# A change to a kernel

A Trainium2 kernel in Tile for eight cores. Each change is traced through the code before it is run; then its result is given, and at the end why.

## The inputs

From the reference program:

~~~python
kernel_name = 'mk_hybrid_d1_jaxref_r8_65cbdb'
~~~

The reference program's inputs, by name, type and shape, before any split over the cores:

~~~text
L0_attn_a_x: bfloat16 [2, 1024, 128]
L0_attn_a_W_qk: bfloat16 [128, 2048]
L0_attn_a_W_out: bfloat16 [1024, 128]
L0_attn_b_W_in: bfloat16 [128, 512]
L0_attn_b_b_in: bfloat16 [512]
L0_attn_b_conv_w: bfloat16 [256, 3]
L0_attn_b_conv_b: bfloat16 [256]
L0_attn_b_W_dt: bfloat16 [256, 64]
L0_attn_b_b_dt: bfloat16 [64]
L0_attn_b_W_B: bfloat16 [256, 64]
L0_attn_b_b_B: bfloat16 [64]
L0_attn_b_W_C: bfloat16 [256, 64]
L0_attn_b_b_C: bfloat16 [64]
L0_attn_b_W_si: bfloat16 [64, 256]
L0_attn_b_b_si: bfloat16 [256]
L0_attn_b_D: bfloat16 [256]
L0_attn_b_W_out: bfloat16 [256, 128]
L0_attn_b_b_out: bfloat16 [128]
L0_ffn_gate_w: bfloat16 [128, 16]
L0_ffn_gate_b: bfloat16 [16]
L0_ffn_shared_wg: bfloat16 [128, 64]
L0_ffn_shared_wu: bfloat16 [128, 64]
L0_ffn_shared_wd: bfloat16 [64, 128]
L0_ffn_experts_wg: bfloat16 [16, 128, 64]
L0_ffn_experts_wu: bfloat16 [16, 128, 64]
L0_ffn_experts_wd: bfloat16 [16, 64, 128]
~~~

## The kernel

This version passes the check below. Parts that the changes do not touch are left out, as marked.

~~~python
import contextlib
import concourse.bass as bass
from concourse import mybir
from concourse.expressions import smax
BF = mybir.dt.bfloat16
F32 = mybir.dt.float32
ACT = mybir.ActivationFunctionType
OP = mybir.AluOpType
PSUM = bass.MemoryType.PSUM
ENG = mybir.EngineType
ORDERED = {ENG.PE, ENG.Activation, ENG.DVE, ENG.Pool}
def input_shard_spec():
    return {"L0_attn_a_x": ("hbm", None, None)}
EPS = 1e-5
def stats_tile(nc, pool, n, name):
    st = pool.tile([128, n, 9], F32, name=name)
    nc.gpsimd.memset(st[:, :, 6:8], 0.0)
    nc.gpsimd.memset(st[:, :, 8:9], 128 * EPS)
    return st
def rsqrt(nc, out, var, half):
    nc.gpsimd.tensor_tensor(out=out, in0=var, in1=half, op=OP.pow)
class LayerNorm:
    def __init__(self, nc, pool, x, half, st, name):
        self.nc, self.x, self.half, self.st = nc, x, half, st
        self.mv = pool.tile([128, 2, 2], F32, name="lnmv" + name)
        self.rs = pool.tile([128, 2], F32, name="lnrs" + name)
    def stats(self, k):
        self.nc.vector.bn_stats(out=self.st[:, k, 0:6], in_=self.x[:, k, :])
    def scale(self, k):
        self.nc.vector.bn_aggr(out=self.mv[:, k, :], in_=self.st[:, k, :])
        rsqrt(self.nc, self.rs[:, k:k + 1], self.mv[:, k, 1:2], self.half[:, 0:1])
    def produced(self):
        for k in range(2):
            self.stats(k)
            self.scale(k)
    def apply(self, out, tiles=(0, 1)):
        for t in tiles:
            self.nc.vector.tensor_scalar(out=out[:, t, :], in0=self.x[:, t, :], scalar1=self.mv[:, t, 0:1], scalar2=self.rs[:, t:t + 1], op0=OP.subtract, op1=OP.mult)
def warm_pe(nc, warm, bank, n):
    for k in range(n):
        nc.tensor.matmul(bank, lhsT=warm[:, 0:128], rhs=warm[:], start=True, stop=True)
def kernel(tc, ins, outs):
    nc = tc.nc
    x = ins["L0_attn_a_x"]
    out = outs[0]
    W = {k.replace("L0_attn_a_", "a_").replace("L0_attn_b_", "b_").replace("L0_ffn_", "f_"): (v[:, :, :] if len(v.shape) == 3 else v[:, :] if len(v.shape) == 2 else v[:]) for k, v in ins.items()}
    es = contextlib.ExitStack()
    with es:
        cp = es.enter_context(tc.tile_pool(name="const", bufs=1))
        wk = es.enter_context(tc.tile_pool(name="work", bufs=2))
        hs = nc.sync.partition_id()
        js = hs // 2
        xk = cp.tile([128, 8, 128], BF, name="xk")
        xs = x[0].rearrange("(kb p) c -> p kb c", p=128)
        nc.sync.dma_start(out=xk[:, 0:4, :], in_=xs[:, 0:4, :])
        nc.scalar.dma_start(out=xk[:, 4:8, :], in_=xs[:, 4:8, :])
        wqk = cp.tile([128, 1024], BF, name="wqk")
        nc.scalar.dma_start(out=wqk[:, 512:1024], in_=W["a_W_qk"][:, 1024:1536])
        nc.scalar.dma_start(out=wqk[:, 0:128], in_=W["a_W_qk"][:, 0:128])
        xo = cp.tile([128, 2, 128], BF, name="xo")
        xv = x[0].rearrange("(i m) c -> i m c", m=128)[:, bass.ds(js * 32, 32), :].rearrange("i (r t) c -> i r (t c)", t=2)
        nc.sync.dma_start(out=xo[:].rearrange("p t c -> p (t c)"), in_=xv)
        nc.sync.dma_start(out=wqk[:, 128:512], in_=W["a_W_qk"][:, 128:512])
        wown = cp.tile([128, 192], BF, name="wown")
        nc.sync.dma_start(out=wown[:, 0:128].rearrange("p (u o d) -> p u o d", u=2, o=1), in_=W["a_W_qk"][:, 1024:2048].rearrange("p (u h d) -> p u h d", u=2, h=8)[:, :, bass.ds(hs, 1), :])
        nc.sync.dma_start(out=wown[:, 128:192], in_=W["a_W_qk"][:, bass.ds(hs * 64 + 512, 64)])
        woown = cp.tile([128, 128], BF, name="woown")
        for u in range(2):
            nc.sync.dma_start(out=woown[64 * u:64 * u + 64, :], in_=W["a_W_out"][bass.ds(hs * 64 + 512 * u, 64), :])
        def load(name, shape, src):
            t = cp.tile(shape, BF, name=name)
            nc.sync.dma_start(out=t[:], in_=src)
            return t
        win = load("win", [128, 512], W["b_W_in"])
        cwb = cp.tile([128, 256, 3], BF, name="cwb")
        nc.sync.dma_start(out=cwb[:], in_=W["b_conv_w"].rearrange("i k -> (i k)").partition_broadcast(128).rearrange("p (i k) -> p i k", k=3))
        binr = load("binr", [1, 256], W["b_b_in"][0:256].rearrange("(o i) -> o i", o=1))
        convb, bing, binm, Dc, bsi = (load(n, [128, 2], s.rearrange("(h p) -> p h", p=128)) for n, s in (
            ("convb", W["b_conv_b"]), ("bing", W["b_b_in"][256:512]), ("binm", W["b_b_in"][0:256]), ("Dc", W["b_D"]), ("bsi", W["b_b_si"])))
        cw = load("cw", [128, 2, 3], W["b_conv_w"].rearrange("(h p) k -> p h k", p=128))
        bdt = cp.tile([128, 1], BF, name="bdt")
        bBr = load("bBr", [1, 64], W["b_b_B"].rearrange("(o i) -> o i", o=1))
        bCr = cp.tile([128, 128], BF, name="bCr")
        nc.gpsimd.memset(bCr[:], 0.0)
        wB = load("wB", [128, 2, 64], W["b_W_B"].rearrange("(h p) s -> p h s", p=128))
        wdt, wC = (cp.tile([128, 2, 128], BF, name="w" + n) for n in ("dt", "C"))
        for k in range(2):
            c = slice(64 * k, 64 * k + 64)
            nc.sync.dma_start(out=bdt[c, :], in_=W["b_b_dt"].rearrange("(p o) -> p o", o=1))
            nc.sync.dma_start(out=bCr[0:1, c], in_=W["b_b_C"].rearrange("(o i) -> o i", o=1))
            for dst, n in ((wdt, "dt"), (wC, "C")):
                nc.sync.dma_start(out=dst[:, :, c], in_=W["b_W_" + n].rearrange("(h p) s -> p h s", p=128))
        wsi = load("wsi", [64, 256], W["b_W_si"])
        wob = load("wob", [128, 2, 128], W["b_W_out"].rearrange("(h p) o -> p h o", p=128))
        bob = load("bob", [128, 128], W["b_b_out"].partition_broadcast(128))
        gw = load("gw", [128, 16], W["f_gate_w"])
        gbias = load("gbias", [128, 16], W["f_gate_b"].partition_broadcast(128))
        swg, swu, swd = (cp.tile([128, 128], BF, name=n) for n in ("swg", "swu", "swd"))
        for v in (swg[:, 64:128], swu[:, 64:128], swd[64:128, :]):
            nc.gpsimd.memset(v, 0.0)
        nc.sync.dma_start(out=swg[:, 0:64], in_=W["f_shared_wg"])
        nc.sync.dma_start(out=swu[:, 0:64], in_=W["f_shared_wu"])
        nc.sync.dma_start(out=swd[0:64, :], in_=W["f_shared_wd"])
        ewg = load("ewg", [128, 16, 64], W["f_experts_wg"].rearrange("e d i -> d e i"))
        ewu = load("ewu", [128, 16, 64], W["f_experts_wu"].rearrange("e d i -> d e i"))
        ewd = load("ewd", [128, 8, 128], W["f_experts_wd"].rearrange("(p e) i o -> (e i) p o", e=2))
        hal = cp.tile([128, 8, 16], BF, name="hal")
        allc = cp.tile([64, 2, 8, 8], F32, name="allc")
        every = cp.tile([64, 4096], BF, name="every")
        with tc.manual_schedule(engines=ORDERED):
            pid = nc.vector.partition_id()
            jv = pid // 2
            bv = pid % 2
            warm = cp.tile([128, 512], BF, name="warm")
            nc.vector.memset(warm[:], 0.0)
            ident = cp.tile([128, 128], BF, name="ident")
            nc.gpsimd.memset(ident[:], 0.0)
            nc.gpsimd.affine_select(out=ident[:], in_=ident[:], compare_op=OP.not_equal, fill=1.0, base=0, pattern=[[-1, 128]], channel_multiplier=1)
            half = cp.tile([128, 4], F32, name="half")
            nc.gpsimd.memset(half[:], -0.5)
            xn = cp.tile([128, 8, 128], BF, name="xn")
            nc.gpsimd.memset(xn[:, :, 0:1], 1.0)
            cmat = cp.tile([128, 128], BF, name="cmat")
            nc.vector.tensor_copy(out=cmat[:], in_=ident[:])
            nc.vector.memset(cmat[0:1, :], -1.0)
            nc.vector.memset(cmat[0:1, 0:1], 0.0)
            mfull = cp.tile([128, 128], BF, name="mfull")
            nc.gpsimd.memset(mfull[:], 1.0)
            nc.gpsimd.affine_select(out=mfull[:], in_=mfull[:], compare_op=OP.is_ge, fill=0.0, base=0, pattern=[[1, 128]], channel_multiplier=-1)
            st = stats_tile(nc, cp, 14, "st")
            mask = cp.tile([128, 2, 2, 16], BF, name="mask")
            def make_mask():
                for k in range(2):
                    nc.vector.tensor_copy(out=mask[:, k, :, :], in_=mfull[:, bass.ds(jv * 32, 32)].rearrange("p (r t) -> p t r", t=2))
            identf = cp.tile([128, 128], F32, name="identf")
            gwc = cp.tile([128, 16], F32, name="gwc")
            sel = cp.tile([128, 8, 128], BF, name="sel")
            G = cp.tile([128, 2, 128], BF, name="G")
            own = cp.tile([128, 3, 130], BF, name="own")
            nc.gpsimd.memset(own[:, :, 128:130], 0.0)
            nc.gpsimd.memset(own[0:1, 1:3, 128:129], 1.0)
            shared = cp.tile([128, 8, 3, 130], BF, name="shared")
            nc.gpsimd.memset(sel[:], 0.0)
            sv = sel[:].rearrange("k p (f i) -> k (p f) i", f=2)
            nc.gpsimd.affine_select(out=sv, in_=sv, compare_op=OP.not_equal, fill=1.0, base=0, pattern=[[-1, 16], [0, 64]], channel_multiplier=1)
            def late_constants():
                nc.gpsimd.tensor_copy(out=identf[:], in_=ident[:])
                nc.gpsimd.memset(G[:], 0.0)
            prep = dict(win=win, cwb=cwb, binr=binr, convb=convb, bing=bing, binm=binm, Dc=Dc, bsi=bsi, cw=cw, bdt=bdt, bBr=bBr, bCr=bCr,
                        wdt=wdt, wB=wB, wC=wC, wsi=wsi, wob=wob, bob=bob, ident=ident, half=half, warm=warm)
            x1, x2, x3 = (cp.tile([128, 2, 128], F32, name="x" + n) for n in "123")
            ln1, ln2, ln3 = (LayerNorm(nc, cp, v, half, st[:, 8 + 2 * k:10 + 2 * k, :], str(k)) for k, v in enumerate((x1, x2, x3)))
            prep_steps, taps = ssm_prep(tc, cp, prep, jv, bv)
            side = {2 + k: [f] for k, f in enumerate(prep_steps)}
            ffnw = (gwc, gbias, swg, swu, swd, ewg, ewu, ewd, ident, identf, sel, G, half, warm)
            x4 = cp.tile([128, 2, 128], BF, name="x4")
            with tc.collective(replica_groups=[list(range(8))], shared_outs=[shared[:], hal[:], allc[:], every[:]], sems=4) as cc:
                def gather(k, dst, src, pattern="R p f -> S p R f", **sizes):
                    inc = cc.remote_dma_broadcast_einops(dst[:], src, remote_sem=cc.sems[k], repeat=pattern, **sizes)
                    cc.wait_inc(cc.sems[k], inc, acquire=[dst[:]])
                def share():
                    f = lambda v: v.rearrange("p u c -> p (u c)") if len(v.shape) == 3 else v.rearrange("p r u c -> p r (u c)")
                    inc = cc.remote_dma_broadcast_einops(f(shared[:]), f(own[:]), remote_sem=cc.sems[3], repeat="R p f -> S p R f")
                    cc.wait_inc(cc.sems[3], inc, acquire=[shared[:]])
                attention(tc, cp, wk, xk, xn, wqk, (wown, woown, own, shared, share), ident, cmat, mask, warm, xo, x1, jv, half, make_mask, side, identf, gw, gwc, ln1, st, late_constants)
                ffn(tc, ln1, x2, ln2, ffnw, "f1", taps)
                def gather_states(s):
                    inc = 0
                    for k in range(2):
                        inc += cc.remote_dma_broadcast_einops(allc[:, k, :, :], s[64 * k:64 * k + 64, :], remote_sem=cc.sems[1], repeat="R p f -> S p R f")
                    cc.wait_inc(cc.sems[1], inc, acquire=[allc[:]])
                ssm(tc, ln2, x3, ln3, prep, lambda s: gather(0, hal, s), gather_states, hal, allc)
                ffn(tc, ln3, x4, None, ffnw, "f2")
                gather(2, every, x4[:].rearrange("p t c -> p (t c)"), "R (i r) f -> S (i R) (r f)", sizes=dict(i=8, r=16, f=256))
            ov = out.rearrange("b (q m) c -> b q (m c)", m=32)
            for b in range(2):
                (nc.sync, nc.scalar)[b].dma_start(out=ov[b], in_=every[b::2, :])
def attention(tc, cp, wk, xk, xn, wqk, sharing, ident, cmat, mask, warm, xo, x1, jv, half, make_mask, side, identf, gw, gwc, ln, st, late_constants):
    nc = tc.nc
    xnT = cp.tile([128, 1024], BF, name="xnT")
    wown, woown, own, shared, share = sharing
    wqT = cp.tile([128, 4, 128], BF, name="wqT")
    wkT = cp.tile([128, 4, 128], BF, name="wkT")
    A = cp.tile([128, 8, 128], BF, name="A")
    def query_key(h):
        return A[:, h, :] if h < 8 else shared[:, h - 8, 0, 0:128]
    def key_output(h):
        return shared[:, h % 8, 2 - h // 8, 0:129]
    qA = cp.tile([128, 8, 8, 2, 32], BF, name="qA")
    xq = cp.tile([128, 8, 2, 16], BF, name="xq")
    with tc.tile_pool(name="sp", bufs=4, space=PSUM) as sp, \
            tc.tile_pool(name="up", bufs=2, space=PSUM) as up, \
            tc.tile_pool(name="ptp", bufs=6) as ptp, \
            tc.tile_pool(name="usp", bufs=3) as usp, \
            tc.tile_pool(name="rcp", bufs=4) as rcp:
        def bank(dt=F32):
            return sp.tile([128, 512] if dt == F32 else [128, 1024], dt, name="S")
        copies = {"a": nc.scalar.copy, "v": nc.vector.tensor_copy}
        def wt(dst, off, blocks, eng):
            wp = bank()
            n = len(blocks)
            for k, g in enumerate(blocks):
                nc.tensor.matmul(wp[:, 128 * k:128 * k + 128], lhsT=wqk[:, off + 128 * g:off + 128 * g + 128], rhs=cmat[:], start=True, stop=True)
            copies[eng](out=dst[:, blocks[0]:blocks[0] + n, :], in_=wp[:, 0:128 * n].rearrange("p (a b) -> p a b", b=128))
        def prod(dst, lhs, rhs, heads, eng):
            wp = up.tile([128, 2, 129], F32, name="Z")[:].rearrange("p a b -> p (a b)")
            for k, h in enumerate(heads):
                r = slice(64 * (h % 2), 64 * (h % 2) + 64)
                nc.tensor.matmul(wp[:, 128 * k:128 * k + 128], lhsT=lhs[r, h // 2, :], rhs=rhs[r, h // 2, :], start=True, stop=True)
            copies[eng](out=dst[:, heads[0]:heads[-1] + 1:2, 0:128], in_=wp[:, 0:128 * len(heads)].rearrange("p (a b) -> p a b", b=128))
        own_sq = wk.tile([128, 1], F32, name="own_sq")
        def own_products():
# ... lines 213 to 215 left out
            wT = wk.tile([128, 2, 128], BF, name="wT")
            nc.scalar.copy(out=wT[:], in_=wp[:, 0:256].rearrange("p (a b) -> p a b", b=128))
            yield
            wp = bank()
            up, lo = slice(64, 128), slice(0, 64)
            nc.tensor.matmul(wp[:, 0:128], lhsT=wT[up, 1, :], rhs=wT[up, 0, :], start=True, stop=True)
            nc.tensor.matmul(wp[:, 128:256], lhsT=wT[up, 0, :], rhs=woown[up, :], start=True, stop=True)
# ... lines 223 to 227 left out
            sq = wk.tile([128, 4, 128], BF, name="sq")
            nc.scalar.activation(out=sq[:, 0, :], in_=own[:, 0, 0:128], func=ACT.Square, accum_out=own_sq[:])
            yield
            nc.vector.tensor_copy(out=own[:, 0, 128:129], in_=own_sq[:])
            share()
            yield
        def queries(p, eng):
            qp = bank()
            for k in range(2):
                nc.tensor.matmul(qp[:, 256 * k:256 * k + 256], lhsT=query_key(2 * p + k), rhs=xq[:].rearrange("p i t r -> p (i t r)"), start=True, stop=True)
            copies[eng](out=qA[:, p, :, :, :].rearrange("p i h q -> p h i q"), in_=qp[:].rearrange("p (h i q) -> p h i q", h=2, i=8))
        def first_queries():
            for k, eng in ((0, "v"), (1, "a")):
                qp = bank()
                nc.tensor.matmul(qp[:, 0:256], lhsT=A[:, k, :], rhs=xq[:].rearrange("p i t r -> p (i t r)"), start=True, stop=True)
                copies[eng](out=qA[:, 0, :, k, :], in_=qp[:, 0:256].rearrange("p (i q) -> p i q", i=8))
        wps = up.tile([128, 512], F32, name="U")
        def dummies(n):
            for k in range(n):
                nc.tensor.matmul(wps[:], lhsT=warm[:, 0:128], rhs=warm[:], start=True, stop=True)
        dummies(6)
        mv = wk.tile([128, 10, 2], F32, name="kmv")
        rs = wk.tile([128, 10], F32, name="krs")
        xqn = wk.tile([128, 2, 128], BF, name="xqn")
        def stats(ks):
            for k in ks:
                nc.vector.bn_stats(out=st[:, k, 0:6], in_=xk[:, k, :] if k < 8 else xo[:, k - 8, :])
        def aggregate(ks):
            for k in ks:
                nc.vector.bn_aggr(out=mv[:, k, :], in_=st[:, k, :])
            rsqrt(nc, rs[:, ks[0]:ks[-1] + 1], mv[:, ks[0]:ks[-1] + 1, 1], half[:, 0:len(ks)])
        def normalize(ks):
            for k in ks:
                out, src = (xn[:, k, 1:128], xk[:, k, 1:128]) if k < 8 else (xqn[:, k - 8, :], xo[:, k - 8, :])
                nc.vector.tensor_scalar(out=out, in0=src, scalar1=mv[:, k, 0:1], scalar2=rs[:, k:k + 1], op0=OP.subtract, op1=OP.mult)
        def trans(ks, eng):
            tp = bank(BF)
            n = 128 * len(ks)
            for k, c in enumerate(ks):
                nc.tensor.transpose(out=tp[:, 128 * k:128 * k + 128], in_=xn[:, c, :], identity=ident[:])
            copies[eng](out=xnT[:, 128 * ks[0]:128 * ks[0] + n], in_=tp[:, 0:n])
        def trans_own():
            tp = bank(BF)
            for t in range(2):
                nc.tensor.transpose(out=tp[:, 128 * t:128 * t + 128], in_=xqn[:, t, :], identity=ident[:])
            nc.scalar.copy(out=xq[:].rearrange("p i t r -> p t i r"), in_=tp[:, 0:256].rearrange("p (t i r) -> p t i r", t=2, r=16))
# ... lines 274 to 304 left out
        S, P, U, UZ = {}, {}, {}, {}
        usl = cp.tile([128, 4, 8, 16], BF, name="usl")
        def score(b):
# ... lines 308 to 314 left out
            P[b] = ptp.tile([128, 512], BF, name="P")
            nc.scalar.activation(out=P[b][:, 0:o], in_=S[b][:, 0:o], func=ACT.Exp, scale=0.125)
            m64 = mask[:].rearrange("p k t r -> p (k t r)")
            if len(kbs) == 1:
                nc.gpsimd.tensor_tensor(out=P[b][:, 0:64], in0=P[b][:, 0:64], in1=m64, op=OP.mult)
            else:
                n = 512 - 64 * kbs[0]
                d = P[b][:, 0:2 * n].rearrange("p (a c) -> p a c", c=n)[:, :, 0:64]
                nc.gpsimd.tensor_tensor(out=d, in0=d, in1=m64.unsqueeze(1).to_broadcast([128, 2, 64]), op=OP.mult)
        def values(b):
            p, kbs = blocks[b]
            if kbs[0] == 0:
                U[p] = up.tile([128, 512], F32, name="U")
            o = 0
            for kb in kbs:
                n = 512 - 64 * kb
                nc.tensor.matmul(U[p][:, 64 * kb:512], lhsT=xn[:, kb, :], rhs=P[b][:, o:o + n], start=(kb == 0), stop=(kb == 4), skip_group_check=True)
                o += n
            if kbs[0] == 4:
                us = usl if p == 7 else usp.tile([128, 4, 8, 16], BF, name="us")
                (nc.scalar.copy if p == 7 else nc.vector.tensor_copy)(out=us[:].rearrange("p a i r -> p i a r"), in_=U[p][:].rearrange("p (i a r) -> p i a r", i=8, a=4))
                UZ[p] = us
        def project(p, k):
            normalized_output(UZ[p], k, key_output(2 * p + k), xo if p + k == 0 else x1)
        def normalized_output(us, k, bh, acc, arm=False):
            zt = bank()[:, 0:258].rearrange("p (t c) -> p t c", t=2) if arm else up.tile([128, 2, 129], F32, name="Z")
            for t in range(2):
                nc.tensor.matmul(zt[:, t, :], lhsT=us[:, 2 * k + t, :, :].rearrange("p i r -> p (i r)"), rhs=bh, start=True, stop=True)
            rc = rcp.tile([128, 2], F32, name="rc")
            nc.vector.reciprocal(out=rc[:], in_=zt[:, :, 128])
            for t in range(2):
                nc.vector.scalar_tensor_tensor(out=x1[:, t, :], in0=zt[:, t, 0:128], scalar=rc[:, t:t + 1], in1=acc[:, t, :], op0=OP.mult, op1=OP.add)
# ... lines 347 to 354 left out
        score(2)
        extra = {0: [lambda: queries(1, "v")], 1: [lambda: prod(A, wqT, wkT, (4, 6), "v")], 2: [lambda: prod(A, wqT, wkT, (5, 7), "a")]}
        for p in range(2, 8):
            extra.setdefault(5 * p - 7, []).append(lambda p=p: queries(p, "vavaaa"[p - 2]))
        for b, fs in side.items():
            extra.setdefault(b, []).extend(fs)
        flag = {}
        def norm_squares(g):
            sq = wk.tile([128, 4, 128], BF, name="sq")
            nc.scalar.activation(out=sq[:], in_=A[:, 4 * g:4 * g + 4, :], func=ACT.Square, accum_out=tr[:, g:g + 1])
        def norm_flag():
            one = bank()
            nc.tensor.matmul(one[0:1, 0:10], lhsT=onesf[:], rhs=tr[:], start=True, stop=True)
            total = wk.tile([1, 1], F32, name="total")
            nc.vector.reduce_sum(out=total[:], in_=one[0:1, 0:10], axis=mybir.AxisListType.X)
            flag["fi"] = wk.tile([1, 1], mybir.dt.int32, name="fi")
            nc.vector.tensor_scalar(out=flag["fi"][:], in0=total[:], scalar1=16.0, scalar2=None, op0=OP.is_le)
        def norm_load():
            flag["v"] = nc.values_load(flag["fi"][:], engines=list(ORDERED) + [ENG.SP], min_val=0, max_val=1)
        def centred_router():
            rc = bank()
            nc.tensor.matmul(rc[:, 0:16], lhsT=c128[:], rhs=gwf[:], start=True, stop=True)
            nc.vector.tensor_copy(out=gwc[:], in_=rc[:, 0:16])
        tr = wk.tile([128, 10], F32, name="tr")
        onesf = wk.tile([128, 1], F32, name="onesf")
        nc.gpsimd.memset(onesf[:], 1.0)
        c128 = wk.tile([128, 128], F32, name="c128")
        gwf = wk.tile([128, 16], F32, name="gwf")
        for g in range(2):
            extra.setdefault((16, 21)[g], []).append(lambda g=g: norm_squares(g))
        extra.setdefault(21, []).append(lambda: nc.vector.tensor_copy(out=tr[:, 2:10], in_=shared[:, :, 0, 128]))
        extra.setdefault(29, []).append(norm_flag)
        extra.setdefault(20, []).append(lambda: nc.vector.tensor_scalar(out=c128[:], in0=identf[:], scalar1=1.0 / 128, scalar2=None, op0=OP.subtract))
        extra.setdefault(17, []).append(lambda: nc.vector.tensor_copy(out=gwf[:], in_=gw[:]))
        extra.setdefault(25, []).append(centred_router)
        extra.setdefault(35, []).append(norm_load)
# ... lines 391 to 400 left out
        wb = up.tile([128, 512], F32, name="U")
        warm_pe(nc, warm, wb[:], 3)
        def with_maxima():
            kidx = cp.tile([128, 1024], F32, name="kidx")
            nc.gpsimd.iota(kidx[:], pattern=[[1, 1024]], base=0, channel_multiplier=0, allow_small_or_imprecise_dtypes=True)
            trow = cp.tile([1, 2, 8, 16], F32, name="trow")
            nc.vector.tensor_copy(out=trow[:].rearrange("p t i r -> p i t r"), in_=kidx[0:1, :].rearrange("p (i m) -> p i m", m=128)[:, :, bass.ds(jv * 32, 32)].rearrange("p i (r t) -> p i t r", t=2))
            later = cp.tile([128, 2, 1024], F32, name="later")
            for t in range(2):
                tk = bank()
                nc.tensor.matmul(tk[:, 0:1], lhsT=trow[:, t, :, :].rearrange("p i r -> p (i r)"), rhs=onesf[0:1, :], start=True, stop=True)
                tok = rcp.tile([128, 1], F32, name="tok")
                nc.vector.tensor_scalar(out=tok[:], in0=tk[:, 0:1], scalar1=0.5, scalar2=None, op0=OP.add)
                nc.vector.tensor_scalar(out=later[:, t, :], in0=kidx[:], scalar1=tok[:], scalar2=-1e30, op0=OP.is_gt, op1=OP.mult)
            ceil = cp.tile([128, 64], BF, name="ceil")
            nc.vector.tensor_scalar(out=ceil[:], in0=mask[:].rearrange("p k t r -> p (k t r)"), scalar1=3e38, scalar2=None, op0=OP.mult)
            Bx = cp.tile([128, 16, 130], BF, name="Bx")
# ... lines 418 to 423 left out
            with tc.For_i(0, 8, 1) as p:
                bp = ptp.tile([128, 2, 130], BF, name="bp")
# ... lines 426 to 428 left out
                qp = ptp.tile([128, 8, 2, 32], BF, name="qp")
                nc.vector.tensor_copy(out=qp[:], in_=qA[:, bass.ds(p, 1), :, :, :].rearrange("p o i h q -> p (o i) h q"))
                for k in range(2):
                    for t in range(2):
                        qc = ptp.tile([128, 8, 16], BF, name="qc")
                        nc.vector.tensor_copy(out=qc[:], in_=qp[:, :, k, 16 * t:16 * t + 16])
                        ms = ptp.tile([128, 1024], F32, name="ms")
# ... lines 436 to 439 left out
                        m = rcp.tile([128, 1], BF, name="m")
# ... lines 441 to 444 left out
                Up = up.tile([128, 512], F32, name="U")
                for kb in range(8):
# ... lines 447 to 449 left out
                    pb = ptp.tile([128, 512], BF, name="P")
                    nc.scalar.activation(out=pb[:, 0:n], in_=sb[:, 0:n], func=ACT.Exp, scale=0.125)
                    nc.vector.tensor_tensor(out=pb[:, 0:64], in0=pb[:, 0:64], in1=ceil[:], op=OP.min)
                    nc.tensor.matmul(Up[:, 64 * kb:512], lhsT=xn[:, kb, :], rhs=pb[:, 0:n], start=(kb == 0), stop=(kb == 7), skip_group_check=True)
                nc.scalar.copy(out=usl[:].rearrange("p a i r -> p i a r"), in_=Up[:].rearrange("p (i a r) -> p i a r", i=8, a=4))
        with tc.If(flag["v"] < 1):
            with_maxima()
        nc.scalar.activation(out=onesf[0:1, 0:1], in_=usl[0:1, 0, 0, 0:1], func=ACT.Silu)
        zt, rc = {}, {}
        for k in range(2):
# ... lines 460 to 463 left out
        for k in range(2):
            rc[k] = rcp.tile([128, 2], F32, name="rc")
# ... lines 466 to 470 left out
def ffn(tc, ln, xout, ln_next, weights, name, beside=()):
    nc, xin, mv, rs = tc.nc, ln.x, ln.mv, ln.rs
    gwc, gbias, swg, swu, swd, ewg, ewu, ewd, ident, identf, sel, G, half, warm = weights
    with tc.tile_pool(name=name + "s", bufs=1, reuse_waits="tile") as fp, \
            tc.tile_pool(name=name + "w", bufs=4, reuse_waits="tile") as fw, \
            tc.tile_pool(name=name + "p", bufs=7, space=PSUM, reuse_waits="tile") as ps, \
            tc.tile_pool(name=name + "q", bufs=1, space=PSUM, reuse_waits="tile") as ps1:
        def bank():
            return ps.tile([128, 512], F32, name="k")
        yb = ps1.tile([128, 4, 128], F32, name="y")
        y, spare = yb[:, 0:2, :], yb[:, 2:4, :].rearrange("p a b -> p (a b)")
        cs = [slice(0, 128), slice(128, 256)]
        def fill(n, first=False):
            for k in range(n):
                nc.tensor.matmul(spare, lhsT=warm[:, 0:128], rhs=warm[:, 0:256], start=first, stop=first, skip_group_check=True)
        xT = fp.tile([128, 256], F32, name="xT")
        xp, rp = [bank(), bank()], [bank(), bank()]
        for t in range(2):
            nc.tensor.transpose(out=xp[t][:, 0:128], in_=xin[:, t, :], identity=identf[:])
            fill(1 + t, True)
            nc.scalar.copy(out=xT[:, cs[t]], in_=xp[t][:, 0:128])
        for t in range(2):
            nc.tensor.matmul(rp[t][:, 0:16], lhsT=xT[:, cs[t]], rhs=gwc[:], start=True, stop=True)
        h = fp.tile([128, 2, 128], BF, name="h")
        hT = fp.tile([128, 256], BF, name="hT")
        z = fp.tile([128, 2, 16], F32, name="z")
        th = fp.tile([128, 2, 16], F32, name="th")
        for t in range(2):
            ln.apply(h, (t,))
            nc.vector.scalar_tensor_tensor(out=z[:, t, :], in0=rp[t][:, 0:16], scalar=rs[:, t:t + 1], in1=gbias[:], op0=OP.mult, op1=OP.add)
            fill(1 + t, True)
            tp = ps.tile([128, 1024], BF, name="k")
            nc.tensor.transpose(out=tp[:, 0:128], in_=h[:, t, :], identity=ident[:])
            nc.scalar.activation(out=th[:, t, :], in_=z[:, t, :], func=ACT.Tanh, scale=0.5)
            nc.scalar.copy(out=hT[:, cs[t]], in_=tp[:, 0:128])
        res = fp.tile([128, 2, 128], F32, name="res")
        for t in range(2):
            nc.gpsimd.tensor_scalar(out=res[:, t, :], in0=xin[:, t, :], scalar1=mv[:, t, 0:1], scalar2=rs[:, t:t + 1], op0=OP.subtract, op1=OP.mult)
        nc.gpsimd.tensor_tensor(out=res[:], in0=xin[:], in1=res[:], op=OP.add)
        for f in beside[:2]:
            f()
        def column(q, k, t):
            o = 256 * t + 128 * k if q == 0 else 256 * k + 128 * t
            return slice(o, o + 128)
        gu, sg, ag, bc, a, gb = {}, {}, {}, {}, {}, {}
        def up(q, part):
            if part == 0:
                gu[q] = (bank(), bank())
            for k in range(2):
                p = 2 * q + k
                nc.tensor.matmul(gu[q][part][:, 256 * k:256 * k + 256], lhsT=(ewg, ewu)[part][:, 2 * p:2 * p + 2, :].rearrange("p a b -> p (a b)"), rhs=hT[:], start=True, stop=True)
        def silu(q):
            sg[q] = fw.tile([128, 512], BF, name="sg")
            nc.scalar.activation(out=sg[q][:], in_=gu[q][0][:], func=ACT.Silu)
        def times_u(q):
            ag[q] = fw.tile([128, 512], BF, name="ag")
            if q == 0:
                for t in range(2):
                    r = slice(256 * t, 256 * t + 256)
                    nc.vector.tensor_tensor(out=ag[0][:, r], in0=sg[0][:, r], in1=gu[0][t][:, 256:512], op=OP.mult)
                return
            nc.vector.tensor_tensor(out=ag[q][:], in0=sg[q][:], in1=gu[q][1][:], op=OP.mult)
        def gate(q):
            bc[q] = bank()
            for k in range(2):
                out = bc[0][:].rearrange("p (t k c) -> p k t c", t=2, k=2)[:, k] if q == 0 else bc[q][:, 256 * k:256 * k + 256].rearrange("p (t c) -> p t c", t=2)
                nc.tensor.matmul(out, lhsT=sel[:, 2 * q + k, :], rhs=GT[:].rearrange("p (t c) -> p t c", t=2), start=True, stop=True)
        def times_gate(q, eng, g):
            a[q] = fw.tile([128, 512], BF, name="a")
            eng.tensor_tensor(out=a[q][:], in0=ag[q][:], in1=g[q][:], op=OP.mult)
        def copy_gate(q):
            gb[q] = fw.tile([128, 512], BF, name="gb")
            nc.scalar.copy(out=gb[q][:], in_=bc[q][:])
        def down(q):
            for k in range(2):
                for t in range(2):
                    nc.tensor.matmul(y[:, t, :], lhsT=a[q][:, column(q, k, t)], rhs=ewd[:, 2 * q + k, :], start=False, stop=(q == 3 and k == 1), skip_group_check=True)
        gu[0] = (bank(), bank())
        sg[0] = fw.tile([128, 512], BF, name="sg")
        for t in range(2):
            if t == 1:
                fill(1, True)
            for part in range(2):
                for k in range(2):
                    nc.tensor.matmul(gu[0][t][:, 256 * part + 128 * k:256 * part + 128 * k + 128], lhsT=(ewg, ewu)[part][:, 2 * k:2 * k + 2, :].rearrange("p a b -> p (a b)"), rhs=hT[:, cs[t]], start=True, stop=True)
            nc.scalar.activation(out=sg[0][:, 256 * t:256 * t + 256], in_=gu[0][t][:, 0:256], func=ACT.Silu)
        sh = bank()
        nc.tensor.matmul(sh[:, 0:256], lhsT=swg[:], rhs=hT[:], start=True, stop=True)
        nc.tensor.matmul(sh[:, 256:512], lhsT=swu[:], rhs=hT[:], start=True, stop=True)
        sgs = fp.tile([128, 256], BF, name="sgs")
        nc.scalar.activation(out=sgs[:], in_=sh[:, 0:256], func=ACT.Silu)
        up(1, 0)
        top = fp.tile([128, 2, 8], F32, name="top")
        rep = fp.tile([128, 2, 16], F32, name="rep")
        den = fp.tile([128, 2], F32, name="den")
        Gu = fp.tile([128, 2, 16], F32, name="Gu")
        for t in range(2):
            nc.vector.max(out=top[:, t, :], in_=z[:, t, :])
        for t in range(2):
            nc.vector.memset(top[:, t, 2:8], -3e38)
        for t in range(2):
            nc.vector.tensor_scalar(out=th[:, t, :], in0=th[:, t, :], scalar1=1.0, scalar2=1e-30, op0=OP.add, op1=OP.max)
            nc.vector.match_replace(out=rep[:, t, :], in_to_replace=top[:, t, :], in_values=z[:, t, :], imm_value=3e38)
        for t in range(2):
            nc.vector.scalar_tensor_tensor(out=Gu[:, t, :], in0=rep[:, t, :], scalar=3e38, in1=th[:, t, :], op0=OP.is_ge, op1=OP.mult, accum_out=den[:, t:t + 1])
        nc.vector.reciprocal(out=den[:], in_=den[:])
        nc.vector.tensor_tensor(out=G[:, :, 0:16], in0=Gu[:], in1=den[:].unsqueeze(2).to_broadcast([128, 2, 16]), op=OP.mult)
        gp = ps.tile([128, 1024], BF, name="k")
        for t in range(2):
            nc.tensor.transpose(out=gp[:, 128 * t:128 * t + 128], in_=G[:, t, :], identity=ident[:])
        silu(1)
        GT = fp.tile([128, 256], BF, name="GT")
        nc.scalar.copy(out=GT[:], in_=gp[:, 0:256])
        up(1, 1)
        times_u(0)
        up(2, 0)
        up(2, 1)
        silu(2)
        gate(0)
        copy_gate(0)
        asd = fp.tile([128, 256], BF, name="asd")
        nc.vector.tensor_tensor(out=asd[:], in0=sgs[:], in1=sh[:, 256:512], op=OP.mult)
        times_gate(0, nc.gpsimd, gb)
        gate(1)
        times_u(1)
        for t in range(2):
            nc.tensor.matmul(y[:, t, :], lhsT=asd[:, cs[t]], rhs=swd[:], start=(t == 0), stop=False, skip_group_check=True)
        up(3, 0)
        silu(3)
        up(3, 1)
        times_u(2)
        times_gate(1, nc.vector, bc)
        gate(2)
        copy_gate(2)
        gate(3)
        copy_gate(3)
        times_u(3)
        times_gate(2, nc.vector, gb)
        times_gate(3, nc.vector, gb)
        fill(4)
        down(0)
        down(1)
        down(2)
        down(3)
        for f in beside[2:]:
            f()
        for t in range(2):
            nc.vector.tensor_tensor(out=xout[:, t, :], in0=y[:, t, :], in1=res[:, t, :], op=OP.add)
        if ln_next is not None:
            ln_next.produced()
def ssm_prep(tc, cp, d, jv, bv):
    nc = tc.nc
    T = lambda shape, dt, name: d.setdefault(name, cp.tile(shape, dt, name=name))
    wtap, btap, fb = T([128, 3, 256], BF, "wtap"), T([128, 3, 256], BF, "btap"), T([128, 13], F32, "fb")
    wBh, bBh, woh = T([128, 2, 2, 64], BF, "wBh"), T([128, 2, 64], BF, "bBh"), T([128, 2, 128], BF, "woh")
    o64, c64, c64t, ones = T([128, 64], BF, "o64"), T([128, 128], BF, "c64"), T([64, 2, 64], BF, "c64t"), T([128, 256], BF, "ones")
    zc, am, sd = T([64, 33], F32, "zc"), T([128, 8, 32], F32, "am"), T([128, 8, 32], F32, "sd")
    vfull, vhalo, vneg = T([128, 4, 8, 2], BF, "vfull"), T([128, 8, 2], BF, "vhalo"), T([128, 8, 2], BF, "vneg")
    T([128, 256], BF, "wsic")
    g = nc.gpsimd
    def clear(v, value=0.0):
        nc.vector.memset(v, value)
    def constants(part):
        if part == 2:
            g.memset(zc[:], 0.0)
            g.memset(fb[:, 9:10], 0.5)
            g.memset(fb[:, 12:13], 1e-5)
            g.memset(am[:, :, 0:1], 0.0)
            g.memset(vfull[:], 1.0)
            g.memset(vfull[:, 0, 0, :], 0.0)
            return
        g.memset(o64[:], 1.0 / 64)
        for k in range(2):
            r = slice(64 * k, 64 * k + 64)
            nc.vector.tensor_tensor(out=c64[r, 0:64], in0=d["ident"][r, r], in1=o64[r, :], op=OP.subtract)
            nc.vector.tensor_tensor(out=c64t[:, k, :], in0=d["ident"][0:64, 0:64], in1=o64[0:64, :], op=OP.subtract)
    def registers():
        d["off"] = nc.vector.snap(smax(16 * (bv + 2 * ((jv + 3) % 4)) - 2 * smax(1 - jv, 0), 0), min_val=0, max_val=112)
        d["bv"] = nc.vector.snap(bv, min_val=0, max_val=1)
        d["jv"] = nc.vector.snap(jv, min_val=0, max_val=3)
    def halo_mask():
        nc.vector.tensor_copy(out=vhalo[:], in_=vfull[:, bass.ds(d["jv"], 1), :, :].rearrange("p o i r -> p (o i) r"))
        nc.vector.tensor_scalar(out=vneg[0:1], in0=vhalo[0:1], scalar1=1.0, scalar2=None, op0=OP.subtract)
    def tap(k):
        g.tensor_tensor(out=wtap[:, k, :], in0=d["win"][:, 0:256], in1=d["cwb"][:, :, k], op=OP.mult)
    def bias_tap(k):
        nc.vector.tensor_tensor(out=btap[0:1, k, :], in0=d["binr"][:], in1=d["cwb"][0:1, :, k], op=OP.mult)
    def half_b():
        nc.vector.tensor_scalar(out=wBh[:], in0=d["wB"][:].unsqueeze(2).to_broadcast([128, 2, 2, 64]), scalar1=0.5, scalar2=None, op0=OP.mult)
        nc.vector.tensor_scalar(out=bBh[0:1], in0=d["bBr"][:].unsqueeze(1).to_broadcast([1, 2, 64]), scalar1=0.5, scalar2=None, op0=OP.mult)
    def half_out():
        nc.vector.tensor_scalar(out=woh[:], in0=d["wob"][:], scalar1=0.5, scalar2=None, op0=OP.mult)
    def biases(k):
# ... lines 664 to 672 left out
        else:
            nc.vector.tensor_tensor(out=fb[:, 0:2], in0=fb[:, 10:12], in1=d["convb"][:], op=OP.add)
            nc.vector.tensor_copy(out=fb[:, 4:6], in_=d["bsi"][:])
    return ([lambda: clear(btap[:])] + [lambda k=k: bias_tap(k) for k in range(2)] + [lambda v=v: clear(v[:]) for v in (bBh, c64, vneg)] + [lambda: clear(ones[:], 1.0), lambda: clear(sd[0:64])]
            + [lambda k=k: constants(k) for k in (1, 2)] + [registers, halo_mask] + [lambda k=k: biases(k) for k in range(4)] + [half_b, half_out],
            [lambda k=k: tap(k) for k in range(3)])
def ssm(tc, ln, x3, ln_next, w, send_halo, send_state, hal, allc):
    nc, x2 = tc.nc, ln.x
    fb, am, sd, zc, woh = w["fb"], w["am"], w["sd"], w["zc"], w["woh"]
    fl = lambda v: v.rearrange("p i r -> p (i r)")
    with tc.tile_pool(name="ss", bufs=1, reuse_waits="tile") as sp, tc.tile_pool(name="ssp", bufs=1, space=PSUM, reuse_waits="tile") as ps:
        wsp = ps.tile([128, 256], F32, name="pA")
        nc.tensor.matmul(wsp[:], lhsT=w["c64t"][:].rearrange("p a b -> p (a b)"), rhs=w["wsi"][:], start=True, stop=True)
        nc.scalar.copy(out=w["wsic"][:], in_=wsp[:])
        bp = ps.tile([128, 256], F32, name="pE")
        cpp = ps.tile([128, 256], F32, name="pF")
        nc.tensor.matmul(bp[:], lhsT=w["bBh"][:].rearrange("p a b -> p (a b)"), rhs=w["ones"][:], start=True, stop=False)
        nc.tensor.matmul(cpp[:], lhsT=w["bCr"][:], rhs=w["ones"][:], start=True, stop=False)
        warm_pe(nc, w["warm"], ps.tile([128, 512], F32, name="pH")[:], 5)
        x2b = sp.tile([128, 2, 128], F32, name="x2b")
        h = sp.tile([128, 2, 128], BF, name="h")
        ln.apply(h)
        nc.gpsimd.tensor_tensor(out=x2b[:], in0=x2[:], in1=w["bob"][:].unsqueeze(1).to_broadcast([128, 2, 128]), op=OP.add)
        wb = ps.tile([128, 512], F32, name="pH")
        hT = sp.tile([128, 8, 34], BF, name="hT")
        hm = sp.tile([128, 8, 2], BF, name="hm")
        for t in range(2):
            tp = ps.tile([128, 128], BF, name="p" + "BD"[t])
# ... lines 701 to 703 left out
            nc.vector.tensor_copy(out=hm[:, :, t], in_=tv[:, :, 15])
            nc.scalar.copy(out=hT[:, :, 2:34].rearrange("p i (r t) -> p t i r", t=2)[:, t], in_=tv)
        send_halo(hm[:].rearrange("p i t -> p (i t)"))
        xp = [ps.tile([128, 8, 32], F32, name="pC"), ps.tile([128, 8, 32], F32, name="pG")]
        xm = sp.tile([128, 2, 256], BF, name="xm")
        nc.vector.tensor_tensor(out=hT[:, :, 0:2], in0=hal[:].rearrange("p a b -> p (a b)")[:, bass.ds(w["off"], 16)].rearrange("p (i r) -> p i r", r=2), in1=w["vhalo"][:], op=OP.mult)
        def conv(hh, taps):
            c = slice(128 * hh, 128 * hh + 128)
            for k in taps:
                nc.tensor.matmul(xp[hh][:, :, 2 - k:32], lhsT=w["wtap"][:, k, c], rhs=hT[:, :, 2:32 + k], start=(k == 2), stop=False, skip_group_check=True)
                if k < 2:
                    nc.tensor.matmul(xp[hh][:, :, 0:2 - k], lhsT=w["btap"][:, k, c], rhs=w["vneg"][:, :, k:2], start=False, stop=False, skip_group_check=True)
        def ahead(hh):
            c = slice(128 * hh, 128 * hh + 128)
            for k in (1, 0):
                nc.tensor.matmul(xp[hh][:, :, 0:2 - k], lhsT=w["wtap"][:, k, c], rhs=hT[:, :, k:2], start=False, stop=(k == 0), skip_group_check=True)
            nc.scalar.activation(out=xm[:, hh, :], in_=fl(xp[hh][:]), func=ACT.Silu, bias=fb[:, hh:hh + 1])
        conv(0, (2, 1, 0))
        conv(1, (2,))
# ... lines 723 to 725 left out
        gp = ps.tile([128, 2, 256], F32, name="pD")
        for hh in range(2):
            nc.tensor.matmul(gp[:, hh, :], lhsT=w["win"][:, 256 + 128 * hh:384 + 128 * hh], rhs=hT[:, :, 2:34], start=True, stop=True)
        tg = sp.tile([128, 2, 256], BF, name="tg")
        dp = ps.tile([128, 256], F32, name="pA")
        proj = lambda hh: ((dp, w["wdt"][:, hh, :]), (bp, w["wBh"][:, hh].rearrange("p a b -> p (a b)")), (cpp, w["wC"][:, hh, :]))
        for hh in range(2):
            for dst, lhsT in proj(hh):
                nc.tensor.matmul(dst[:], lhsT=lhsT, rhs=xm[:, hh, :], start=(hh == 0 and dst is dp), stop=(hh == 1))
        dx = sp.tile([128, 2, 256], BF, name="dx")
        def skip(hh):
            nc.gpsimd.tensor_scalar(out=dx[:, hh, :], in0=xm[:, hh, :], scalar1=fb[:, 2 + hh:3 + hh], scalar2=fb[:, 4 + hh:5 + hh], op0=OP.mult, op1=OP.add)
        skip(0)
        t_ = sp.tile([128, 8, 32], F32, name="t_")
        nc.scalar.activation(out=fl(t_[:]), in_=dp[:], func=ACT.Tanh, scale=0.5, bias=fb[:, 8:9])
        pl = sp.tile([128, 8, 32], F32, name="pl")
        nc.scalar.activation(out=am[:, :, 1:32], in_=t_[:, :, 1:32], func=ACT.Identity, scale=-0.5, bias=fb[:, 9:10])
        nc.gpsimd.tensor_scalar(out=sd[0:64, :, 0:1], in0=t_[0:64, :, 0:1], scalar1=-0.5, scalar2=0.5, op0=OP.mult, op1=OP.add)
        skip(1)
        nc.vector.scalar_tensor_tensor(out=fl(sd[64:128]), in0=fl(t_[64:128]), scalar=1.0, in1=bp[64:128], op0=OP.add, op1=OP.mult)
        nc.vector.tensor_tensor_scan(out=fl(pl[:]), data0=fl(am[:]), data1=fl(sd[:]), initial=0.0, op0=OP.mult, op1=OP.add)
        mine = sp.tile([128, 8], F32, name="mine")
        nc.vector.tensor_copy(out=mine[:], in_=pl[:, :, 31])
        send_state(mine)
        qx = sp.tile([128, 2, 256], BF, name="qx")
        for hh in range(2):
            nc.scalar.activation(out=tg[:, hh, :], in_=gp[:, hh, :], func=ACT.Tanh, scale=0.5, bias=fb[:, 6 + hh:7 + hh])
        cs = sp.tile([64, 8, 32], F32, name="cs")
        y = sp.tile([128, 8, 32], BF, name="y")
        nc.vector.tensor_tensor(out=fl(cs[:]), in0=fl(pl[0:64]), in1=cpp[0:64], op=OP.mult)
        nc.vector.tensor_tensor(out=fl(y[64:128]), in0=fl(pl[64:128]), in1=cpp[64:128], op=OP.mult)
        sg = sp.tile([128, 2, 256], BF, name="sg")
# ... lines 758 to 760 left out
        qo = ps.tile([128, 2, 128], F32, name="pD")
# ... lines 762 to 764 left out
        pc = sp.tile([64, 2, 8, 4], F32, name="pc")
        nc.vector.tensor_copy(out=pc[:].rearrange("p a i j -> p a j i"), in_=allc[:].rearrange("p a (j b) i -> p a j b i", b=2)[:, :, :, bass.ds(w["bv"], 1), :].rearrange("p a j b i -> p a j (b i)"))
        nc.vector.tensor_tensor_scan(out=zc[:, 1:33], data0=fl(pc[:, 0]), data1=fl(pc[:, 1]), initial=0.0, op0=OP.mult, op1=OP.add)
        even = lambda v, t: v.rearrange("p i (r t) -> p t i r", t=2)[:, t]
        before = zc[:, 0:32].rearrange("p (i j) -> p i j", j=4)[:, :, bass.ds(w["jv"], 1)].to_broadcast([64, 8, 16])
        for t in range(2):
            nc.vector.tensor_tensor(out=even(y[0:64], t), in0=even(cs[:], t), in1=before, op=OP.mult)
        nc.vector.tensor_tensor(out=x2b[:], in0=qo[:], in1=x2b[:], op=OP.add)
        yf = fl(y[:])
        warm_pe(nc, w["warm"], wb[:], 2)
        bank = lambda v: [ps.tile([128, 128], F32, name="p" + n) for n in v]
        yc, yo = bank("AG"), bank("FD")
        sip = ps.tile([128, 2, 256], F32, name="pC")
        vp = [ps.tile([128, 1], F32, name="p" + n) for n in "EB"]
        y3 = sp.tile([128, 2, 256], BF, name="y3")
        ysq = sp.tile([128, 2, 128], BF, name="ysq")
        rs = sp.tile([128, 2], F32, name="rs")
        for t in range(2):
            nc.tensor.matmul(yc[t][:], lhsT=w["c64"][:], rhs=yf[:, t:256:2], start=True, stop=True)
            nc.scalar.activation(out=ysq[:, t, :], in_=yc[t][:], func=ACT.Square)
        for hh in range(2):
            nc.tensor.matmul(sip[:, hh, :], lhsT=w["wsic"][:, 128 * hh:128 * hh + 128], rhs=yf, start=True, stop=True)
        for t in range(2):
            nc.tensor.matmul(vp[t][:], lhsT=ysq[:, t, :], rhs=w["o64"][:, 0:1], start=True, stop=True)
            nc.scalar.activation(out=rs[:, t:t + 1], in_=vp[t][:], func=ACT.Identity, bias=fb[:, 12:13])
            nc.gpsimd.tensor_tensor(out=rs[:, t:t + 1], in0=rs[:, t:t + 1], in1=w["half"][:, 0:1], op=OP.pow)
        for t in range(2):
            nc.vector.tensor_tensor(out=y3[:, :, t:256:2], in0=sip[:, :, t:256:2], in1=sg[:, :, t:256:2], op=OP.mult)
# ... lines 793 to 803 left out
~~~

## The check

Each version is built for the chip and then run in the instruction-level simulator with its race detector on. The run must end, and the outputs must be finite and agree with the reference within bounds. A version can fail by a data race, a semaphore race, a deadlock, NaN or inf, wrong values, a read of memory that it has not written, or a refusal by the build. The simulator fills memory that was never written with NaN and refuses most reads of bytes that still belong to an earlier tile. Tile gives a tile its slot at its first write; tiles of one tag take their slots in the order in which the code first writes them, while other ready work may be reordered; a deadlock over slots is found when the kernel is built.

## Change 1, to the kernel above

~~~diff
--- before.py
+++ after.py
@@ -95,12 +95,10 @@
         bob = load("bob", [128, 128], W["b_b_out"].partition_broadcast(128))
         gw = load("gw", [128, 16], W["f_gate_w"])
         gbias = load("gbias", [128, 16], W["f_gate_b"].partition_broadcast(128))
-        swg, swu, swd = (cp.tile([128, 128], BF, name=n) for n in ("swg", "swu", "swd"))
-        for v in (swg[:, 64:128], swu[:, 64:128], swd[64:128, :]):
-            nc.gpsimd.memset(v, 0.0)
-        nc.sync.dma_start(out=swg[:, 0:64], in_=W["f_shared_wg"])
-        nc.sync.dma_start(out=swu[:, 0:64], in_=W["f_shared_wu"])
-        nc.sync.dma_start(out=swd[0:64, :], in_=W["f_shared_wd"])
+        swg, swu = load("swg", [128, 64], W["f_shared_wg"]), load("swu", [128, 64], W["f_shared_wu"])
+        swd = cp.tile([128, 128], BF, name="swd")
+        for k in range(2):
+            nc.sync.dma_start(out=swd[64 * k:64 * k + 64, :], in_=W["f_shared_wd"])
         ewg = load("ewg", [128, 16, 64], W["f_experts_wg"].rearrange("e d i -> d e i"))
         ewu = load("ewu", [128, 16, 64], W["f_experts_wu"].rearrange("e d i -> d e i"))
         ewd = load("ewd", [128, 8, 128], W["f_experts_wd"].rearrange("(p e) i o -> (e i) p o", e=2))
@@ -555,10 +553,12 @@
                     nc.tensor.matmul(gu[0][t][:, 256 * part + 128 * k:256 * part + 128 * k + 128], lhsT=(ewg, ewu)[part][:, 2 * k:2 * k + 2, :].rearrange("p a b -> p (a b)"), rhs=hT[:, cs[t]], start=True, stop=True)
             nc.scalar.activation(out=sg[0][:, 256 * t:256 * t + 256], in_=gu[0][t][:, 0:256], func=ACT.Silu)
         sh = bank()
-        nc.tensor.matmul(sh[:, 0:256], lhsT=swg[:], rhs=hT[:], start=True, stop=True)
-        nc.tensor.matmul(sh[:, 256:512], lhsT=swu[:], rhs=hT[:], start=True, stop=True)
-        sgs = fp.tile([128, 256], BF, name="sgs")
-        nc.scalar.activation(out=sgs[:], in_=sh[:, 0:256], func=ACT.Silu)
+        half_of = lambda t: slice(64 * t, 64 * t + 64)
+        for k, wgt in enumerate((swg, swu)):
+            for t in range(2):
+                nc.tensor.matmul(sh[half_of(t), cs[k]], lhsT=wgt[:], rhs=hT[:, cs[t]], start=True, stop=True)
+        sgs = fp.tile([128, 128], BF, name="sgs")
+        nc.scalar.activation(out=sgs[:], in_=sh[:, 0:128], func=ACT.Silu)
         up(1, 0)
         top = fp.tile([128, 2, 8], F32, name="top")
         rep = fp.tile([128, 2, 16], F32, name="rep")
@@ -588,13 +588,13 @@
         silu(2)
         gate(0)
         copy_gate(0)
-        asd = fp.tile([128, 256], BF, name="asd")
-        nc.vector.tensor_tensor(out=asd[:], in0=sgs[:], in1=sh[:, 256:512], op=OP.mult)
+        asd = fp.tile([128, 128], BF, name="asd")
+        nc.vector.tensor_tensor(out=asd[:], in0=sgs[:], in1=sh[:, 128:256], op=OP.mult)
         times_gate(0, nc.gpsimd, gb)
         gate(1)
         times_u(1)
         for t in range(2):
-            nc.tensor.matmul(y[:, t, :], lhsT=asd[:, cs[t]], rhs=swd[:], start=(t == 0), stop=False, skip_group_check=True)
+            nc.tensor.matmul(y[:, t, :], lhsT=asd[half_of(t), :], rhs=swd[half_of(t), :], start=(t == 0), stop=False, skip_group_check=True)
         up(3, 0)
         silu(3)
         up(3, 1)
~~~

### Trace

1. The hunks, in diff order.
 - Hunk 1: `swg` and `swu` become [128, 64] tiles made by `load`. `swd` stays [128, 128] and is filled by two DMAs, one per 64-partition half. The three gpsimd memsets go away.
 - Hunk 2: `sh` (PSUM pool `ps`, tag "k") is written by four matmuls at `sh[half_of(t), cs[k]]`. `sgs` shrinks to [128, 128] and Silu reads `sh[:, 0:128]`.
 - Hunk 3: `asd` shrinks to [128, 128], with in1 `sh[:, 128:256]`. The shared down product takes `asd[half_of(t), :]` and `swd[half_of(t), :]` into `y[:, t, :]`, which lies in the bank of `yb`.

2. Weights, hunk 1. `load` allocates the tile under its own name and DMAs the whole source. The old code put `W["f_shared_wg"]` into `swg[:, 0:64]`, so that source is [128, 64] and fills the new tile exactly. `W["f_shared_wd"]` went into `swd[0:64, :]`, so it is [64, 128]. With k=0 the DMA fills partitions 0 to 63, and with k=1 partitions 64 to 127. Every byte of `swd` now comes from a DMA, and the removed memsets covered only padding that no longer exists. The tuple `ffnw` still carries the same three names, and both calls of `ffn` unpack them in the same places. SBUF use falls.

3. Shapes, hunk 2. `half_of(0)` is 0:64 and `half_of(1)` is 64:128. `cs[0]` is 0:128 and `cs[1]` is 128:256.
 - k=0, t=0: lhsT `swg` is [128, 64], rhs `hT[:, 0:128]` is [128, 128], and the output is `sh[0:64, 0:128]`.
 - k=0, t=1: rhs `hT[:, 128:256]`, output `sh[64:128, 0:128]`.
 - k=1, t=0: `swu`, output `sh[0:64, 128:256]`.
 - k=1, t=1: `swu`, output `sh[64:128, 128:256]`.
 The contraction is 128 partitions each time, M is 64 and N is 128. Columns 0:128 hold the gate product and 128:256 the up product, with token half t on partition half t. Output starts of 0 and 64 are legal column tiles.

4. Does a `start=True` here erase something still needed? The Trainium skill's PSUM page says such a matmul clears the written bits, not the data, over the bank and the quadrants written. Matmuls t=0 touch quadrants 0 and 1, and t=1 touch 2 and 3. The k=1 pair clears bits of the k=0 pair's quadrants, but each of the four is a complete group with `stop=True` and nothing adds to it later. The data stays.

5. Do the two column tiles of `sh` conflict with each other? Both write the same bank, on different partitions: t=0 on 0 to 63 and t=1 on 64 to 127. That same page states that different column tiles may access one bank at once on disjoint partitions. Both use all 128 rows, so no row tiling arises. This place is clean.

6. Readers of `sh`. Silu reads all 128 partitions of columns 0:128, written by the k=0 pair. The multiply reads `sgs` [128, 128] against `sh[:, 128:256]` [128, 128], written by the k=1 pair. It has one PSUM input on VectorE and an SBUF output, so the operands are legal. Tile orders TensorE against ScalarE and VectorE on this bank. Columns 256:512 of `sh` are not read any more.

7. Values, hunk 3. `asd[64t + i, m]` holds hidden unit i of token m in half t. The matmul contracts partitions 64t to 64t+63 against `swd` on the same partitions, which hold the same weight copy. The output is 128 tokens by 128 channels in `y[:, t, :]`. Previously the rows above 63 were zeros, so the arithmetic agrees.

8. Flags of `y`. t=0 has `start=True`, which clears the bits of the bank in all four quadrants. t=1 has `start=False` on other columns, whose bits are then clear, so it overwrites. The `down` matmuls accumulate afterwards. The flags are unchanged, and `fill(4)` touches only the `spare` columns.

9. Which part of the array does each of these two matmuls use? For t=0 both operands start at SBUF partition 0 with K=64, so the row tile is rows 0 to 63. For t=1 both start at partition 64 with K=64, so the row tile is rows 64 to 127. The TensorE page ties the row position to the start partition of the operands, and says that matmuls in distinct row groups run concurrently, starting about 4 ns apart.

10. Which bank do they write? `yb` is `ps1.tile([128, 4, 128], F32)`, which is 2048 bytes per partition, one whole bank. `y[:, 0, :]` is bytes 0 to 511 and `y[:, 1, :]` is bytes 512 to 1023 of that bank, on all 128 partitions. So rows 0 to 63 and rows 64 to 127 of the array write the same bank and the same four quadrants.

11. Does anything order the two? They are neighbours in the loop `for t in range(2)`, with no PE instruction between them. The operands `asd` and `swd` are ready for both at the same moment, since one `tensor_tensor` writes all of `asd`. Both are on TensorE, so the only order is the queue. The PSUM page warns that different row tiles may not access one PSUM bank at the same time and that software must synchronise them. Disjoint columns do not help: the page has such writes raise PSUM_COLLISION at 4 or more fp32 columns, and here there are 128. Tile supplies only queue order for a TensorE pair, and that is not enough across row tiles.

12. Does the older code give the same exposure? Before the change both used `asd[:, cs[t]]` with K=128, the whole array, so no row tiles existed. In `prod`, the printed calls pass heads of one parity, (4, 6) and (5, 7), so `r` is the same row half throughout a bank. The printed `own_products` matmuls into `wp` both use `up`. Its remaining lines are left out and are not relied on. So the printed code keeps one row half per bank, and hunk 3 is the first printed place that mixes two.

13. Neighbours of the pair. Before it comes `gate(1)`, with K=128 into another bank; after it comes `up(3, 0)`, also K=128 into another bank. The later `down(0)` writes `y` with K=128, after further full-array matmuls. Only the t=0 and t=1 pair is at issue, in both the "f1" and "f2" calls.

14. Weighing. The weight loads, shapes, written bits, column tiles and arithmetic all hold. The fault is the pair of half-height matmuls from row tiles 0 and 64 into the single bank of `yb`, back to back with nothing but queue order. It holds on every schedule, since PE order is fixed by `manual_schedule`, and it is met first in the first `ffn` call. The forecast is a PSUM bank conflict reported as a race. The remaining doubt is whether the check models row-tile concurrency; if it does not, the values come out right.

Verdict before the run: it fails with a data race (chance of passing: 17 in 100).

### Result

The version failed with a data race.

~~~text
concourse.bass_interp.WorkerRaceCondition: Worker process crashed during simulation: 1 (exit code 1), 2 (exit code 1), 3 (exit code 1), 4 (exit code 1), 5 (exit code 1), 6 (exit code 1), 7 (exit code 1), 8 (exit code 1)
Worker 1 raised bass_rust.PsumBankConflict: PSUM bank conflict (core 0): PE WRITE(y_1108) and the earlier PE WRITE(y_1108) both use PSUM bank 7, partitions 0-31, and nothing orders them: the earlier instruction is PE instruction #524 and engine PE is only synchronized with PE instructions through #502. PSUM collision: two Tensor Engine matmuls from different row tiles (stationary operands at SBUF partitions 0 and 64, tiling mode 64x128) write the same PSUM bank quadrant (partitions 0-127 and 0-127) without ordering. The PE array runs different row tiles of one tiling mode concurrently; on trn2 [cut]
Prior Instruction I-1223 :  PE Matmult wait:S[DMAHW4_88]>=80 out=[dt.float32@y_1108_set:[[512, 128], [1, 128]]] in=[dt.bfloat16@swd_166_set:[[128, 64], [1, 128]], dt.bfloat16@asd_1214_set:[[128, 64], [1, 128]]] start_tensor_calc=True stop_tensor_calc=False tile_size=(64, 128) tile_position=(0, 0) ldweights=False  layer=timed_kernel
Current Instruction I-1224 :  PE Matmult wait:S[DMAHW5_88]>=80 out=[dt.float32@y_1108_set+128:[[512, 128], [1, 128]]] in=[dt.bfloat16@swd_166_set+8192:[[128, 64], [1, 128]], dt.bfloat16@asd_1214_set+8192:[[128, 64], [1, 128]]] start_tensor_calc=False stop_tensor_calc=False tile_size=(64, 128) tile_position=(64, 0) ldweights=False  layer=timed_kernel
Prior Instruction Traceback:
File "kernel.py", line 164, in kernel
ffn(tc, ln1, x2, ln2, ffnw, "f1", taps)
File "kernel.py", line 597, in ffn
nc.tensor.matmul(y[:, t, :], lhsT=asd[half_of(t), :], rhs=swd[half_of(t), :], start=(t == 0), stop=False, skip_group_check=True)
~~~

## Trying a fix

Steps 9 to 11 found it: I-1223 at `tile_position=(0, 0)` and I-1224 at (64, 0) write `y_1108`, bank 7. The message is cut at its end. A repair needs one full-height row tile; zeroed opposite halves of `asd` give that without another bank.

~~~diff
--- before.py
+++ after.py
@@ -589,11 +589,13 @@
         gate(0)
         copy_gate(0)
-        asd = fp.tile([128, 128], BF, name="asd")
-        nc.vector.tensor_tensor(out=asd[:], in0=sgs[:], in1=sh[:, 128:256], op=OP.mult)
+        asd = fp.tile([128, 256], BF, name="asd")
+        for t in range(2):
+            nc.vector.memset(asd[half_of(1 - t), cs[t]], 0.0)
+            nc.vector.tensor_tensor(out=asd[half_of(t), cs[t]], in0=sgs[half_of(t), :], in1=sh[half_of(t), 128:256], op=OP.mult)
         times_gate(0, nc.gpsimd, gb)
         gate(1)
         times_u(1)
         for t in range(2):
-            nc.tensor.matmul(y[:, t, :], lhsT=asd[half_of(t), :], rhs=swd[half_of(t), :], start=(t == 0), stop=False, skip_group_check=True)
+            nc.tensor.matmul(y[:, t, :], lhsT=asd[:, cs[t]], rhs=swd[:], start=(t == 0), stop=False, skip_group_check=True)
         up(3, 0)
         silu(3)
~~~

Both products now contract all 128 partitions, so queue order suffices. The zeroed rows meet finite copies in `swd` and add nothing. The four Vector writes cover every byte of `asd` once, and its 512 bytes per partition equal the original size. The PSUM pools still take eight banks. Column tiles of `sh` are unchanged and ran before the reported pair. A later hidden fault or the bounds remain small risks. Chance of passing: 93 in 100.

The patched version passed the check.

The run confirms that full-height products into `y` give right values with no reported race; the patched version was not run on a chip. The patch cures the fault. It gives up the narrow `asd` and the half-height down pair, and splits one multiply into two beside two memsets. "A repair needs one full-height row tile" is too strong: separate banks, or a semaphore wait between the two matmuls, would also separate them.

## Why change 1 failed

The deciding rule is in the Trainium skill's PSUM page: two row tiles may not write one bank and quadrant at the same time, and software must order them. Before the change, K=128 kept both matmuls in one full-height row tile, where queue order is enough.

The fault is real on a chip too: that page measured two such writes raising error 1004 at 4 or more fp32 columns, and here there are 128.

The trace in hindsight. The forecast was right, by the real cause. Step 11 decided it, on steps 9 and 10. One clause of step 11 is false: `swd` is not ready for both matmuls at the same moment, since two DMAs fill its halves, and the message shows the two matmuls waiting on different DMA semaphores. Those waits do not order the two against each other, so the finding stands. Step 12 set aside the left-out lines of `own_products` and did not rest on them. The result settles the doubt left open in step 14: the simulator does model row-tile concurrency within one bank. The column-tile writes to `sh` that step 5 cleared stand unchanged in the patched version, so the simulator accepts them.

To carry over. When a change cuts the contraction of matmuls so that they fall in different row tiles of one tiling mode, as with operands that start at SBUF partitions 0 and 64 here, check whether they write the same quadrant of one PSUM bank with no wait or explicit drain that keeps them apart: queue order on TensorE does not separate such row tiles, even for disjoint columns.
